# A change to a kernel

A Trainium2 kernel in raw Bass. Each change is traced through the code before it is run; then its result is given, and at the end why.

## The inputs

From the reference program:

~~~python
kernel_name = 'mk_adaln_d1_jaxref_r8_900f2b'
~~~

The reference program's inputs, by name, type and shape:

~~~text
L0_attn_x: float32 [8, 512, 128]
L0_attn_W_in: float32 [384, 128]
L0_attn_W_zxbcdt: float32 [772, 128]
L0_attn_conv_w: float32 [512, 4]
L0_attn_conv_b: float32 [512]
L0_attn_dt_bias: float32 [4]
L0_attn_A_log: float32 [4]
L0_attn_D_param: float32 [4]
L0_attn_norm_pre_w: float32 [128]
L0_attn_norm_gated_w: float32 [256]
L0_attn_W_out: float32 [128, 256]
L0_ffn_w_router: float32 [128, 8]
L0_ffn_w1: float32 [8, 128, 512]
L0_ffn_b1: float32 [8, 512]
L0_ffn_w2: float32 [8, 512, 128]
L0_ffn_b2: float32 [8, 128]
L0_c: float32 [8, 128]
L0_wmod: float32 [128, 768]
~~~

## The kernel

This version passes the check below. Parts that the changes do not touch are left out, as marked.

~~~python
import numpy as np
import concourse.bass as bass
from concourse import mybir
from contextlib import ExitStack
P = 128
F32 = mybir.dt.float32
ALU = mybir.AluOpType
ACT = mybir.ActivationFunctionType
AX = mybir.AxisListType.X
EPS = 1e-5
BIG = 1.0e30
WHOLE = 12582912.0
TOPK = 2
I32, U32 = mybir.dt.int32, mybir.dt.uint32
def wait(eng, sem, value):
    if isinstance(value, int) and value <= 0:
        return
    eng.wait_ge(sem, value)
def slots(eng, n, lag, body):
    for s in range(lag):
        body(s)
    with eng.Fori(lag, n) as s:
        body(s)
    for s in range(n, n + lag):
        body(s)
def few_slots(n, ahead, lag, body):
    for s in range(-ahead, n + lag):
        body(s, s % 2)
def inside(i, n):
    return not isinstance(i, int) or 0 <= i < n
def build(nc, x, W_in, W_z, conv_w, conv_b, dt_bias, A_log, D_param, norm_pre_w, norm_gated_w, W_out,
          w_router, w1, b1, w2, b2, c_in, wmod, consts, out):
    NB, T, D = x.shape
    NC = T // P
    NT = NB * NC
    NX = norm_gated_w.shape[0] // P
    DI = NX * P
    NH = A_log.shape[0]
    HD = DI // NH
    NBLK = NX + 2
    KC = conv_w.shape[1]
    NE, _, HID = w1.shape
    NK = HID // P
    XB0, DT0 = DI, DI + NBLK * P
    assert D == P and T == 512
    NTOK = NB * T
    RING = 32
    AHEAD = 26
    FLY = 8
    EARLY_TILES = 2
    READ = 8
    TK = NT + NE - 1
    TILES = TOPK * TK
    TKP = (TK + READ - 1) // READ * READ
    ROW = 3 * P + 4
    C = layout(NB, NC, NE, TK)
    row_d = nc.dram_tensor("token_rows", [NTOK, 3 * P], F32, kind="Internal").ap()
    sum_d = nc.dram_tensor("half_summed_rows", [TK * P, ROW], F32, kind="Internal").ap()
    mod_d = nc.dram_tensor("modulation_rows", [4, NB, P], F32, kind="Internal").ap()
    with ExitStack() as ctx:
        def sb(name, shape, dt=F32):
            return ctx.enter_context(nc.sbuf_tensor(name, shape, dt))
        def pb(name, shape, dt=F32):
            return ctx.enter_context(nc.psum_tensor(name, shape, dt))
        def sem(name):
            return ctx.enter_context(nc.semaphore(name))
        x_sb = sb("x_sb", [P, NB, NC, P])
# ... lines 68 to 73 left out
        ident, triS, triI = cst[:, 0:P], cst[:, P:2 * P], cst[:, 2 * P:3 * P]
# ... lines 75 to 78 left out
        NR = NE * NK + NBLK + NX + 1 + NB
# ... lines 80 to 92 left out
        modrow = sb("modrow", [NB, 4, P])
# ... lines 94 to 97 left out
        mod = sb("mod", [P, 6, NB])
        gsign = sb("gsign", [NB, 2, P])
        gabs = sb("gabs", [NB, 2, P])
        gaB = sb("gaB", [P, NB, P])
        woB = sb("woB", [P, NB, NX, P])
        gbB = sb("gbB", [P, NB, P])
# ... lines 104 to 106 left out
        rstd = sb("rstd", [P, NT])
        nmr = sb("nmr", [P, NT])
# ... lines 109 to 112 left out
        big = sb("big", [P, 8, T])
        t1, t2, sq, rb = (big[:, i, :] for i in range(4, 8))
        hq = sb("hq", [P, 2, 2, T])
        xbcT = sb("xbcT", [P, 2, NBLK, T])
# ... lines 117 to 143 left out
        ms = sb("ms", [P, 2, 1])
        rg = sb("rg", [P, 2, 1])
        nhalf = sb("nhalf", [P, 1])
        xh2 = [big[:, 2 * i:2 * i + 2, :].rearrange("p b t -> p (b t)") for i in range(2)]
        xm = [big[:, 4 + 2 * i:6 + 2 * i, :].rearrange("p b t -> p (b t)") for i in range(2)]
        h2T = M4
        shB, scB = (xbcT[:, 0, 2 * i:2 * i + 2, :].rearrange("p k (a d) -> p (k a) d", d=P) for i in range(2))
        NP = 2 * NC
        NA = NT * NE
        def part(i, n):
            return hold[:, i:i + n]
        eq, rest, place, where = (part(i * NA, NA).rearrange("p (a e) -> p a e", e=NE) for i in range(4))
# ... lines 156 to 163 left out
        NV = 3
# ... lines 165 to 196 left out
        bank = [pb(f"bank{i}", [P, 512]) for i in range(8)]
        s_cst, s_wts, s_moe = sem("constants_loaded"), sem("weights_loaded"), sem("moe_weights_loaded")
        s_x = [sem(f"x_loaded_{b}") for b in range(NB)]
        s_cst2 = sem("tables_loaded")
        s_one, s_pre, s_prd, s_pra = sem("memsets_done"), sem("prep_pe"), sem("prep_dve"), sem("prep_act")
# ... lines 202 to 204 left out
        s_st, s_stc, s_rs, s_rl2 = sem("stats_part"), sem("stats_done"), sem("rstd_ready"), sem("rstf_step")
# ... lines 206 to 219 left out
        b_sd, b_S, b_Y, b_yo, b_yd, b_ys, b_yz, b_ss = (sem("b_sdec"), sem("b_state"), sem("b_Y"), sem("b_yo"), sem("b_yd"),
                                                        sem("b_ysum"), sem("b_yz"), sem("b_ss"))
        b_ms, b_rg, b_yT, b_yTe, b_O, b_x2 = (sem("b_ms"), sem("b_rg"), sem("b_yT"), sem("b_yT_evac"), sem("b_out"),
                                              sem("b_x2"))
        s_link = sem("softplus_link")
        s_mr2 = sem("mod_rows_product")
        s_mr, s_md, s_mb = sem("mod_rows"), sem("mod_rows_stored"), sem("mod_rows_spread")
        c_nm, c_xh, c_sx, c_xm, c_T, c_ev, c_lg = (sem("c_offsets"), sem("c_normalised"), sem("c_scaled"), sem("c_shifted"),
                                                   sem("c_transposed"), sem("c_columns"), sem("c_logits"))
        c_h2 = [sem(f"c_rows_stored_{g}") for g in range(NB // 2)]
        s_xr, s_gr, s_bl, s_blank = sem("x_rows_stored"), sem("gate_rows_stored"), sem("blank_rows_stored"), sem("blank_ready")
        c_link, c_exi, c_exp = sem("c_link"), sem("c_exp_in"), sem("c_exp")
        c_nv = sem("c_normalised_too")
# ... lines 233 to 241 left out
        HALF = NT * NH // 2
        dt_bank = (5, 6)
        def half(ap, g):
            return ap[:, g * HALF:(g + 1) * HALF]
        def flat(ap):
            return ap[:, :, :].rearrange("p a h -> p (a h)")
        def first_at(b, c, chunk_no):
            return isinstance(b, int) and NC * b + c == chunk_no
        block = ctx.enter_context(nc.Block())
        LAG_Y, LAG_T, LAG_O = 2, 3, 4
        CONV0, CONV1, CONV_T, CONV2 = -7, -6, -5, -4
        def at(b, par, c, lag):
            db, cc = (c - lag) // NC, (c - lag) % NC
            b2 = b + db
            if not inside(b2, NB):
                return None
            return NC * b2 + cc, b2, (par + db) % 2, cc
        EARLY = NBLK
        def late(i):
            return None if i is None or (isinstance(i[0], int) and i[0] < EARLY) else i
        def run_b(slot, drain):
            def batch(b, par):
                for c in range(NC):
                    slot(b, par, c)
# ... lines 266 to 275 left out
        def phase_b(eng, slot, drain):
            for batch in run_b(slot, drain):
                with eng.Fori(1, NB // 2 - 1) as j:
                    batch(2 * j, 0)
                    batch(2 * j + 1, 1)
        def lane(first, i):
            return first + i if 0 <= i < TK else None
        def landed(eng, sems, g):
            if g >= 0:
                eng.wait_ge(sems[g % FLY], 16 * (g // FLY + 1))
        def by_head(ap):
            return ap.rearrange("p (h q) -> p h q", h=NH)
        def per_head(ap, n):
            return ap.unsqueeze(2).broadcast_to([P, NH, n])
        def tokens(ap, b):
            return ap[:, bass.ds(b, 1), :].rearrange("p b t -> p (b t)")
        def chunk(ap, k):
            return ap[:, :, :, :].rearrange("p b c d -> p (b c) d")[:, bass.ds(k, 1), :].rearrange("p a d -> p (a d)")
        @block.sync
        def _(sp):
            for dst, src in ((cst[:, 0:3 * P], consts[:, 0:3 * P]), (rows[R_B1:R_CB, :], b1.rearrange("e (k p) -> (e k) p", p=P)),
# ... lines 297 to 299 left out
                             (rows[R_C:NR, :], c_in)):
                sp.dma_start(dst, src).then_inc(s_cst, 16)
            def x_load(b):
                sp.dma_start(x_sb[:, b, :, :], x[b, :, :].rearrange("(c p) d -> p c d", p=P)).then_inc(s_x[b], 16)
            for b in range(2):
                x_load(b)
# ... lines 306 to 308 left out
                x_load(b)
            sp.dma_start(cst[:, rope.stop:], consts[:, rope.stop:]).then_inc(s_ids, 16)
            sp.wait_ge(s_mr, 1)
            sp.dma_start(mod_d.rearrange("i b d -> b i d"), modrow[:, :, :]).then_inc(s_md, 16)
            sp.wait_ge(s_md, 16)
            for dst, i in ((gaB, 2), (gbB, 3)):
                sp.dma_start(dst[:, :, :], mod_d[i:i + 1, :, :].broadcast_to([P, NB, P])).then_inc(s_gB, 16)
            sp.wait_ge(s_x[NB - 1], 16)
            sp.dma_start(wr[:, 0:NE], w_router).then_inc(s_moe, 16)
            sp.dma_start(wall[:, :, 0:HID], w1.rearrange("e d h -> d e h")).then_inc(s_moe, 16)
            for k in range(NK):
                sp.dma_start(wall[:, :, W2 + k * P:W2 + (k + 1) * P], w2[:, k * P:(k + 1) * P, :].rearrange("e p d -> p e d")
                             ).then_inc(s_moe, 16)
            sp.dma_start(wall[:, :, WB2:], b2.rearrange("(a e) d -> a e d", a=1).broadcast_to([P, NE, P])).then_inc(s_moe, 16)
            def blanks(first, last):
                sp.dma_start(sum_d[first * P:last * P, :].rearrange("(n p) d -> p n d", p=P),
                             blank[:, :].unsqueeze(1).broadcast_to([P, last - first, ROW])).then_inc(s_bl, 16)
            sp.wait_ge(s_blank, 2)
            blanks(0, TK // 2)
            def fetch(b, par):
                wait(sp, b_z, NC * (b - 1))
                sp.dma_start(hq[:, par, 0, :], tokens(hT, b)).then_inc(s_hq[par], 16)
            def x_rows(b):
                sp.wait_ge(b_x2, NC * (b + 1))
                sp.dma_start(row_d[bass.ds(b * T, T), P:2 * P].rearrange("(c p) d -> p c d", p=P),
                             x_sb[:, bass.ds(b, 1), :, :].rearrange("p b c d -> p (b c) d")).then_inc(s_xr, 16)
            for par in range(2):
                sp.wait_ge(a_h, par + 1)
                fetch(par, par)
            sp.wait_ge(s_gB, 32)
            for b in range(NB):
                sp.dma_start(row_d[b * T:(b + 1) * T, 2 * P:3 * P].rearrange("(c p) d -> p c d", p=P),
                             gbB[:, b:b + 1, :].broadcast_to([P, NC, P])).then_inc(s_gr, 16)
            blanks(TK // 2, TK)
            sp.wait_ge(a_h, NB)
            with sp.Fori(1, NB // 2) as j:
                for par in range(2):
                    fetch(2 * j + par, par)
                    x_rows(2 * j + par - 2)
            sp.wait_ge(b_Y, NC * (NB - 1))
            for i, dst in enumerate((shB, scB)):
                sp.dma_start(dst, mod_d[i:i + 1, :, :].broadcast_to([P, NB, P])).then_inc(s_mb, 16)
            for b in (NB - 2, NB - 1):
                x_rows(b)
            for g in range(NB // 2):
                sp.wait_ge(c_xm, 2 * g + 2)
                for i in range(2):
                    b = 2 * g + i
                    sp.dma_start(row_d[b * T:(b + 1) * T, 0:P].rearrange("(c p) d -> p c d", p=P),
                                 xm[g % 2][:, i * T:(i + 1) * T].rearrange("p (c d) -> p c d", d=P)).then_inc(c_h2[g], 16)
            sp.wait_ge(t_tab, 1)
            for n in range(TK):
                e = sp.value_load(t_exp[0:1, n:n + 1], min_val=0, max_val=NE - 1)
# ... lines 362 to 374 left out
        def _(act):
# ... lines 376 to 378 left out
            for dst, src in ((small[:, 0:NH], dt_bias.rearrange("(a h) -> a h", a=1)),
# ... lines 380 to 383 left out
                             (cw[:, :, :], conv_w.rearrange("(k p) t -> p k t", p=P))):
                act.dma_start(dst, src).then_inc(s_wts, 16)
            act.wait_ge(s_prd, 1)
            nc.scalar.activation(siluc[:, 0, :], cols[:, R_C:NR], ACT.Exp, scale=-1.0).then_inc(s_pra, 1)
            act.wait_ge(s_one, 1)
            def rstds(n, part):
                act.wait_ge(s_stc, n)
                nc.scalar.activation(lnv[:, part], mv[:, 1, part], ACT.Ln, bias=eps[:, 0:1]).then_inc(s_rl2, 1)
                act.wait_ge(s_rl2, n)
                nc.scalar.activation(rstd[:, part], lnv[:, part], ACT.Exp, scale=-0.5).then_inc(s_rs, 1)
            rstds(1, slice(0, NT // 2))
            def conv_first(n, j, o):
                act.wait_ge(b_cv, n + 1)
                wait(act, b_cs, n - 3)
                nc.scalar.activation(acc[j], o[:, :], ACT.Identity, scale=cwh[:, j, KC - 1:KC],
                                     bias=cbh[:, j:j + 1]).then_inc(b_acc, 1)
            def dt_exp(g):
                act.wait_ge(s_dv, 5 * g + 2)
                nc.scalar.activation(half(dts[:, 2, :], g), half(dts[:, 1, :], g), ACT.Exp, scale=-1.0).then_inc(s_da, 1)
            def dt_ln(g):
                act.wait_ge(s_dv, 5 * g + 3)
                nc.scalar.activation(half(dts[:, 4, :], g), half(dts[:, 3, :], g), ACT.Ln).then_inc(s_da, 1)
            def dt_decays(g):
                act.wait_ge(s_dp, g + 1)
                nc.scalar.activation(dec[:, :, g * HALF:(g + 1) * HALF], bank[dt_bank[g]][:, 0:3 * HALF].rearrange(
                    "p (i n) -> p i n", i=3), ACT.Exp).then_inc(s_da, 1)
# ... lines 410 to 455 left out
            def slot(b, par, c):
# ... lines 457 to 473 left out
                if i := at(b, par, c, 0):
# ... lines 475 to 477 left out
                    wait(act, b_St, k - 3)
                    nc.scalar.activation(xB[:, cc, :], bank[2][:, 0:DI + P], ACT.Copy).then_inc(b_Te, 1)
                if i := at(b, par, c, LAG_T):
                    k, _, _, cc = i
                    act.wait_ge(b_yT, k + 1)
                    wait(act, b_O, k - 1)
                    nc.scalar.activation(ynT[:, cc % 2, :], bank[6][:, 0:DI], ACT.Copy).then_inc(b_yTe, 1)
                    wait(act, b_ms, k - 1)
                    nc.scalar.activation(junk[:, :], yz[:, cc % 2, :], ACT.Square, scale=float(DI) ** -0.5,
# ... lines 487 to 495 left out
                if i := at(b, par, c, -1):
                    k, _, _, cc = i
                    wait(act, b_L, k - 1)
                    for h in range(NH):
                        ins = nc.scalar.activation(rhsL[cc % 2][:, h * P:(h + 1) * P], triI, ACT.Copy,
                                                   scale=dtA[:, bass.ds(k, 1), h])
                    ins.then_inc(b_rl, 1)
                if i := at(b, par, c, CONV_T):
                    n, _, _, j = i
# ... lines 505 to 507 left out
                if i := late(at(b, par, c, CONV0)):
                    conv_first(i[0], i[3], bank[i[3] % 2])
            act.wait_ge(s_dv, 4)
            def normalised(b):
                g, i = b // 2, b % 2
                act.wait_ge(c_nm, 1 if b < NB - 2 else 2)
                wait(act, c_sx, b - 3)
                for c in range(NC // 2):
                    k = NC * b + c
                    ins = nc.scalar.activation(xh2[g % 2][:, i * T + c * P:i * T + (c + 1) * P], x_sb[:, b, c, :], ACT.Identity,
                                               scale=rstd[:, k:k + 1], bias=nmr[:, k:k + 1])
                ins.then_inc(c_xh, 1)
            def columns(b):
                act.wait_ge(c_T, b + 1)
                wait(act, c_lg, b - 1)
                nc.scalar.activation(h2T[b % 2][:, :], bank[b % 2][:, :], ACT.Copy).then_inc(c_ev, 1)
            def drain(i):
                if i == 0:
                    act.preload_act_table_set("natural_log_exp_and_others")
                if i == 1:
                    rstds(3, slice(0, NT - NP))
                if i >= 2:
                    normalised(i - 2)
            phase_b(act, slot, drain)
            normalised(3)
            rstds(4, slice(NT - NP, NT))
            columns(0)
            normalised(4)
            columns(1)
            normalised(5)
            columns(2)
            normalised(6)
            columns(3)
            normalised(7)
            for b in range(4, NB):
                columns(b)
            act.wait_ge(c_exi, 2)
            nc.scalar.activation(ex, ex, ACT.Exp).then_inc(c_exp, 1)
            act.preload_act_table(ACT.Gelu_apprx_tanh)
            def gelus(first, i):
                if (n := lane(first, i + 1)) is not None:
                    act.wait_ge(e_T, n + 1)
                    wait(act, e_h, n - 1)
                    nc.scalar.activation(xtT[:, n % 2, :], bank[2 + n % 2][:, 0:P], ACT.Copy).then_inc(e_Te, 1)
                if (g := lane(first, i)) is not None:
                    act.wait_ge(e_h, g + 1)
                    wait(act, e_o, g - 1)
                    for k in range(NK):
                        ins = nc.scalar.activation(gT[g % 2][:, k * P:(k + 1) * P], bank[g % 2][:, k * P:(k + 1) * P],
                                                   ACT.Gelu_apprx_tanh, bias=wc[:, g % 3, WB1 + k:WB1 + k + 1])
                    ins.then_inc(e_g, 1)
            for first in (0, TK):
                for i in range(-1, TK):
# ... lines 561 to 647 left out
            def gather(t):
                landed(pool, e_sc, t - RING)
                landed(pool, e_ld, t - FLY)
                nc.gpsimd.indirect_dma_start(xt[t % RING][:, 0:3 * P], None, row_d,
                                             bass.IndirectOffsetOnAxis(src_ix[:, t:t + 1], 0)).then_inc(e_ld[t % FLY], 16)
# ... lines 653 to 670 left out
        def _(dve):
            def stats(b):
                dve.wait_ge(s_x[b], 16)
                for c in range(NC):
                    ins = nc.vector.bn_stats(st6[:, NC * b + c, :], x_sb[:, b, c, :])
                ins.then_inc(s_st, 1)
            def mean_var(n, part, counted):
                dve.wait_ge(s_st, counted)
                me, mo, qe, qo = (st6[:, part, i] for i in (1, 4, 2, 5))
                mean, var, diff, q = (mv[:, i, part] for i in range(4))
                nc.vector.tensor_tensor(mean, me, mo, ALU.add)
                nc.vector.tensor_tensor(diff, me, mo, ALU.subtract)
                nc.vector.tensor_tensor(q, qe, qo, ALU.add).then_inc(s_ag, 1)
                dve.wait_ge(s_ag, 2 * n - 1)
                nc.vector.tensor_scalar(mean, mean, 0.5, None, ALU.mult)
                nc.vector.scalar_tensor_tensor(out=diff, in0=diff, scalar=0.25, in1=diff, op0=ALU.mult, op1=ALU.mult
                                               ).then_inc(s_ag, 1)
                dve.wait_ge(s_ag, 2 * n)
                nc.vector.scalar_tensor_tensor(out=var, in0=q, scalar=1.0 / P, in1=diff, op0=ALU.mult, op1=ALU.add
                                               ).then_inc(s_stc, 1)
                dve.wait_ge(s_stc, n)
            def offsets(n, part, ready):
                dve.wait_ge(s_rs, n)
                nc.vector.scalar_tensor_tensor(out=nmr[:, part], in0=mv[:, 0, part], scalar=-1.0, in1=rstd[:, part],
                                               op0=ALU.mult, op1=ALU.mult).then_inc(ready, 1)
# ... lines 696 to 718 left out
            mean_var(1, slice(0, NT // 2), NB // 2)
            def modulation_rows():
                dve.wait_ge(s_mr2, 1)
                raw = bank[6][0:NB, 0:4 * P].rearrange("p (a d) -> p a d", d=P)
                nc.vector.tensor_copy(modrow[:, 0, :], raw[:, 1, :])
                nc.vector.tensor_scalar(modrow[:, 1, :], raw[:, 2, :], 1.0, None, ALU.add)
                nc.vector.tensor_copy(modrow[:, 2, :], raw[:, 0, :])
                nc.vector.tensor_copy(modrow[:, 3, :], raw[:, 3, :]).then_inc(s_prd, 1)
                dve.wait_ge(s_prd, 7)
                g = modrow[:, 2:4, :]
# ... lines 729 to 733 left out
                dve.wait_ge(s_prd, 9)
                nc.vector.tensor_tensor(g, gabs[:, :, :], gsign[:, :, :], ALU.mult).then_inc(s_mr, 1)
                dve.wait_ge(s_mr, 1)
                nc.vector.sem_inc(s_prd, 1)
            def projection_weights():
                dve.wait_ge(s_pre, 4)
                npw = cols[:, R_NP:R_NP + 1]
                nc.vector.tensor_scalar(wzT[:, 0:DI], bank[3][:, 0:DI], npw, 0.5, ALU.mult, ALU.mult)
                nc.vector.tensor_scalar(wzT[:, DI:4 * P], bank[3][:, DI:4 * P], npw, None, ALU.mult)
                nc.vector.tensor_scalar(wzT[:, 4 * P:DT0], bank[4][:, 0:DT0 - 4 * P], npw, None, ALU.mult)
                nc.vector.tensor_scalar(wdt[:, :], bank[4][:, DT0 - 4 * P:DT0 - 4 * P + NH], npw, None, ALU.mult).then_inc(s_prd, 1)
                nc.vector.tensor_copy(hb[:, :], bank[5][:, 4 * P - 3 * NH:4 * P]).then_inc(s_prd, 1)
                for k in range(NX):
                    ins = nc.vector.tensor_scalar(woT[:, k, :], bank[7][:, k * P:(k + 1) * P], cols[:, R_NG + k:R_NG + k + 1], None,
                                                  ALU.mult)
                ins.then_inc(s_prd, 1)
            def gate_columns():
                dve.wait_ge(s_pre, 5)
                nc.vector.tensor_copy(mod[:, 2, :], bank[7][:, 2 * P:2 * P + NB]).then_inc(s_prd, 1)
            def conv_weights():
                dve.wait_ge(s_pra, 2)
                nc.vector.tensor_scalar(negA[:, :], negA[:, :], -1.0, None, ALU.mult)
                nc.vector.tensor_scalar(cwh[:, :, :], cw[:, :, :], 0.5, None, ALU.mult)
                nc.vector.tensor_scalar(cbh[:, :], cols[:, R_CB:R_NG], 0.5, None, ALU.mult).then_inc(s_prd, 1)
            def normalise(b, xh):
                for c in range(NC if b == 0 else NC - 1):
                    k = NC * b + c
                    ins = nc.vector.tensor_scalar(xh[:, c * P:(c + 1) * P], x_sb[:, b, c, :], mv[:, 0, k:k + 1],
                                                  rstd[:, k:k + 1], ALU.subtract, ALU.mult)
                return ins
            def conv_taps(n, j, o):
                dve.wait_ge(b_acc, n + 1)
                for t in range(1, KC):
                    ins = nc.vector.scalar_tensor_tensor(out=acc[j][:, t:T], in0=o[:, 0:T - t],
                                                         scalar=cwh[:, j, KC - 1 - t:KC - t], in1=acc[j][:, t:T],
                                                         op0=ALU.mult, op1=ALU.add)
                    if t < KC - 1:
                        ins.then_inc(b_tap, 1)
                        dve.wait_ge(b_tap, (KC - 2) * n + t)
                ins.then_inc(b_tp, 1)
            chain = [0]
            def link(ins):
                chain[0] += 1
                ins.then_inc(s_link, 1)
                dve.wait_ge(s_link, chain[0])
            def dt_head(g):
                dve.wait_ge(a_d, NB // 2 * (g + 1))
                v, av = half(dts[:, 0, :], g), half(dts[:, 1, :], g)
                nc.vector.tensor_tensor(v.rearrange("p (a h) -> p a h", h=NH),
                                        bank[dt_bank[g]][:, 3 * P:3 * P + HALF].rearrange("p (a h) -> p a h", h=NH),
                                        hb[:, 0:NH].unsqueeze(1).broadcast_to([P, NT // 2, NH]), ALU.add).then_inc(s_dv, 1)
                dve.wait_ge(s_dv, 5 * g + 1)
                nc.vector.scalar_tensor_tensor(out=av, in0=v, scalar=-1.0, in1=v, op0=ALU.mult, op1=ALU.max).then_inc(s_dv, 1)
            def dt_poly(g):
                u, w, tmp = half(dts[:, 2, :], g), half(dts[:, 3, :], g), half(dts[:, 5, :], g)
                dve.wait_ge(s_da, 3 * g + 1)
                nc.vector.tensor_scalar(w, u, 1.0, None, ALU.add).then_inc(s_dv, 1)
                link(nc.vector.tensor_scalar(tmp, u, -0.25, 1.0 / 3, ALU.mult, ALU.add))
                link(nc.vector.tensor_tensor(tmp, tmp, u, ALU.mult))
                link(nc.vector.tensor_scalar(tmp, tmp, -1.0, 0.5, ALU.mult, ALU.add))
                link(nc.vector.tensor_tensor(tmp, tmp, u, ALU.mult))
                link(nc.vector.tensor_scalar(tmp, tmp, -1.0, 1.0, ALU.mult, ALU.add))
                link(nc.vector.tensor_tensor(tmp, tmp, u, ALU.mult))
            def dt_tail(g):
                v, u, lw, tmp = (half(dts[:, i, :], g) for i in (0, 2, 4, 5))
                dve.wait_ge(s_da, 3 * g + 2)
                link(nc.vector.tensor_tensor(lw, lw, tmp, ALU.subtract))
                link(nc.vector.scalar_tensor_tensor(out=lw, in0=u, scalar=1.0 / 64, in1=lw, op0=ALU.is_ge, op1=ALU.mult))
                link(nc.vector.tensor_tensor(tmp, tmp, lw, ALU.add))
                link(nc.vector.scalar_tensor_tensor(out=half(flat(dt_), g), in0=v, scalar=0.0, in1=tmp, op0=ALU.max, op1=ALU.add))
                if g == 0:
                    dve.wait_ge(s_prd, 15)
                some = slice(g * NT // 2, (g + 1) * NT // 2)
                nc.vector.tensor_tensor(dtA[:, some, :], dt_[:, some, :], negA[:, :].unsqueeze(1).broadcast_to([P, NT // 2, NH]),
                                        ALU.mult).then_inc(s_dv, 1)
            def dt_end(g):
                dve.wait_ge(s_da, 3 * g + 3)
                nc.vector.tensor_tensor(half(flat(dtdec), g), half(flat(dt_), g), half(dec[:, 0, :], g), ALU.mult).then_inc(s_dv, 1)
# ... lines 812 to 857 left out
            def slot(b, par, c):
# ... lines 859 to 880 left out
                if i := at(b, par, c, LAG_Y):
                    k, kb, _, cc = i
                    dve.wait_ge(b_Y, k + 1)
                    wait(dve, b_ys, k)
                    dve.wait_ge(b_xD, k + 1)
# ... lines 886 to 910 left out
                if i := at(b, par, c, LAG_O + 1):
                    k, _, _, cc = i
                    dve.wait_ge(b_x2, k + 1)
                    nc.vector.bn_stats(st6[:, bass.ds(k, 1), :].rearrange("p a m -> p (a m)"),
                                       chunk(x_sb, k)).then_inc(s_st, 1)
            def spread(ap, b):
                return ap[:, b:b + 1, :].broadcast_to([P, NC, P])
            def normal(b):
                g, i = b // 2, b % 2
                dve.wait_ge(c_nm, 1 if b < NB - 2 else 2)
                for c in range(NC // 2, NC):
                    k = NC * b + c
                    ins = nc.vector.tensor_scalar(xh2[g % 2][:, i * T + c * P:i * T + (c + 1) * P], x_sb[:, b, c, :],
                                                  mv[:, 0, k:k + 1], rstd[:, k:k + 1], ALU.subtract, ALU.mult)
                ins.then_inc(c_nv, 1)
            def scale(b):
                g, part = b // 2, slice(b % 2 * T, (b % 2 + 1) * T)
                dve.wait_ge(c_xh, b + 1)
                dve.wait_ge(c_nv, b + 1)
                wait(dve, c_T, b - 3)
                if g > 1:
                    dve.wait_ge(c_h2[g - 2], 32)
                nc.vector.tensor_tensor(xm[g % 2][:, part].rearrange("p (c d) -> p c d", d=P),
                                        xh2[g % 2][:, part].rearrange("p (c d) -> p c d", d=P), spread(scB, b), ALU.mult
                                        ).then_inc(c_sx, 1)
            def shift(b):
                rows_ = xm[b // 2 % 2][:, b % 2 * T:(b % 2 + 1) * T].rearrange("p (c d) -> p c d", d=P)
                dve.wait_ge(c_sx, b + 1)
                nc.vector.tensor_tensor(rows_, rows_, spread(shB, b), ALU.add).then_inc(c_xm, 1)
            def drain(i):
                if i == 0:
                    mean_var(3, slice(0, NT - NP), NB + NT - NP)
                if i == 2:
                    offsets(3, slice(0, NT - NP), c_nm)
                    normal(0)
                if i == 3:
                    dve.wait_ge(s_mb, 32)
                    normal(1)
                    scale(0)
                if i == 4:
                    normal(2)
                    scale(1)
                    shift(0)
            phase_b(dve, slot, drain)
            mean_var(4, slice(NT - NP, NT), NB + NT)
            normal(3)
            scale(2)
            shift(1)
            offsets(4, slice(NT - NP, NT), c_nm)
            for b in range(4, NB):
                normal(b)
                scale(b - 1)
                shift(b - 2)
            scale(NB - 1)
            shift(NB - 2)
            shift(NB - 1)
            nlink = [0]
            def link(ins):
                nlink[0] += 1
                ins.then_inc(c_link, 1)
                return nlink[0]
            def after(n):
                dve.wait_ge(c_link, n)
            def bc(a):
                return a.unsqueeze(2).broadcast_to([P, a.shape[1], NE])
            def per_expert(a, n):
                return a.unsqueeze(1).broadcast_to([P, n, NE])
            lg = bank[2][:, 0:NA].rearrange("p (a e) -> p a e", e=NE)
            def first_max(src, k):
                after(link(nc.vector.tensor_reduce(top[:, k, :], src, AX, ALU.max)))
            def first_of(src, k):
                after(link(nc.vector.tensor_tensor(eq, src, bc(top[:, k, :]), ALU.is_equal)))
                after(link(nc.vector.tensor_tensor(eq, eq, per_expert(desc[:, :], NT), ALU.mult)))
                after(link(nc.vector.tensor_reduce(pick[:, :], eq, AX, ALU.max)))
                nc.vector.tensor_tensor(oh[:, k, :, :], eq, bc(pick[:, :]), ALU.is_equal).then_inc(c_oh, 1)
            def counts(k):
                dve.wait_ge(c_cnt, k + 1)
                nc.vector.tensor_copy(count[:, k, :], bank[4 + 2 * k][:, 0:NA]).then_inc(c_cb, 1)
# ... lines 989 to 1002 left out
            def experts_of(k):
                after(link(nc.vector.scalar_tensor_tensor(out=ends_e[:, k, :], in0=first_e[:, k, :], scalar=1.0 / P,
                                                          in1=tiles_e[:, k, :], op0=ALU.mult, op1=ALU.add)))
                after(link(nc.vector.tensor_tensor(spans, bc(cst[:, C["tile"]]), per_expert(ends_e[:, k, :], TK), ALU.is_ge)))
                after(link(nc.vector.tensor_reduce(in_tile[:, :], spans, AX, ALU.add)))
                nc.vector.tensor_scalar(t_exp[:, k * TKP:k * TKP + TK], in_tile[0:1, :], float(NE - 1), None, ALU.min
                                        ).then_inc(t_tab, 1)
# ... lines 1010 to 1044 left out
            def expert_weights(n):
                k, i = n // TK, n % TK
                if i % READ == 0:
                    dve.load(chosen, t_exp[0:1, k * TKP + i:k * TKP + i + READ])
                e = dve.snap(chosen[i % READ], min_val=0, max_val=NE - 1)
                wait(dve, e_o, n - 2)
                wait(dve, e_b, n - 2)
                some = slice(HID if n < TK else 0, WW)
                nc.vector.tensor_copy(wc[:, n % 3, some], wall[:, bass.ds(e, 1), some].rearrange("p e w -> p (e w)")).then_inc(e_w, 1)
# ... lines 1054 to 1098 left out
        def _(pe):
            pe.wait_ge(s_cst, 16 * 6)
            nc.tensor.transpose(bank[0][:, 0:NR], rows[0:NR, :], ident[0:NR, 0:NR]).then_inc(s_pre, 1)
            def keep_busy(n):
                for _ in range(n):
                    nc.tensor.matmul(bank[1][:, 0:P], ident, ident, start=True, stop=True)
# ... lines 1105 to 1107 left out
            for j in range(2):
                mm = nc.tensor.matmul(bank[5][:, j * NB:(j + 1) * NB], wmod_sb[:, j * P:(j + 1) * P], siluc[:, 1, :],
                                      start=True, stop=True)
            mm.then_inc(s_pre, 1)
            pe.wait_ge(s_win, 16)
            nc.tensor.transpose(bank[2][:, 0:P], win[:, :], ident).then_inc(s_pre, 1)
            nc.tensor.matmul(bank[6][0:NB, 0:4 * P], siluc[:, 1, :], wmod_sb[:, 2 * P:6 * P], start=True, stop=True
                             ).then_inc(s_mr2, 1)
# ... lines 1116 to 1122 left out
            pe.wait_ge(s_prd, 5)
            nc.tensor.matmul(bank[5][:, 4 * P - 3 * NH:4 * P], ones[0:1, :], small[:, :], start=True, stop=True).then_inc(s_pre, 1)
            def conv_proj(n, b, j, o, free):
                wait(pe, b_tp, free)
                nc.tensor.matmul(o[:, :], wzT[:, XB0 + j * P:XB0 + (j + 1) * P], tokens(hT, b),
                                 start=True, stop=True).then_inc(b_cv, 1)
            def decay_sums(g):
                pe.wait_ge(s_dv, 5 * g + 4)
                o = bank[dt_bank[g]]
                for i, m in enumerate((triS, triI, ones[:, :])):
                    mm = nc.tensor.matmul(o[:, i * HALF:(i + 1) * HALF], m, half(flat(dtA), g), start=True, stop=True)
                mm.then_inc(s_dp, 1)
            def phase_a(s, par):
# ... lines 1136 to 1142 left out
                if s == 1:
                    pe.wait_ge(s_mr, 1)
                    pe.wait_ge(s_prd, 13)
                    nc.tensor.transpose(bank[7][:, 2 * P:2 * P + NB], modrow[:, 2, :], ident[0:NB, 0:NB]).then_inc(s_pre, 1)
                if inside(s - 1, NB):
                    pe.wait_ge(a_ev, s)
                    wait(pe, a_t1, s - 1)
# ... lines 1150 to 1184 left out
            def slot(b, par, c):
# ... lines 1186 to 1246 left out
                if i := at(b, par, c, LAG_O):
                    k, kb, kpar, cc = i
                    nxt = at(b, par, c, LAG_T)
                    pe.wait_ge(b_yTe, k + 2 if nxt else k + 1)
                    if not nxt:
                        wait(pe, b_x2, k)
# ... lines 1253 to 1255 left out
                                              start=(i == 0), stop=(i == NX - 1))
                    mm.then_inc(b_O, 1)
            def turn(b):
                pe.wait_ge(c_xm, b + 1)
                wait(pe, c_ev, b - 1)
                for c in range(NC):
                    mm = nc.tensor.transpose(bank[b % 2][:, c * P:(c + 1) * P],
                                             xm[b // 2 % 2][:, b % 2 * T + c * P:b % 2 * T + (c + 1) * P], ident)
                mm.then_inc(c_T, 1)
            def logits(b):
                pe.wait_ge(c_ev, b + 1)
                for c in range(NC):
                    k = NC * b + c
                    mm = nc.tensor.matmul(bank[2][:, k * NE:k * NE + P], h2T[b % 2][:, c * P:(c + 1) * P], wr[:, :],
                                          start=True, stop=True)
                mm.then_inc(c_lg, 1)
            phase_b(pe, slot, lambda i: None)
            pe.wait_ge(s_moe, 16 * 7)
            for b in range(NB + 1):
                if b < NB:
                    turn(b)
                if b > 0:
                    logits(b - 1)
            def count_up(k):
                pe.wait_ge(c_oh, k + 1)
                one = oh[:, k, :, :].rearrange("p a e -> p (a e)")
                for j in range(2):
                    mm = nc.tensor.matmul(bank[4 + 2 * k][:, j * P:(j + 1) * P], one[:, j * P:(j + 1) * P], ones[:, :],
                                          start=True, stop=True)
                mm.then_inc(c_cnt, 1)
                ranks, same = bank[3 + 4 * k], cst[:, C["same"]]
                nc.tensor.matmul(ranks[:, 0:NA], triI, one, start=True, stop=False)
                pe.wait_ge(c_cb, k + 1)
                z = C["zero"].start
                nc.tensor.matmul(ranks[:, 0:NA], count[:, k, 0:P], cst[:, z + P:z + 3 * P], start=False, stop=False)
                nc.tensor.matmul(ranks[:, 0:NA], count[:, k, P:2 * P], cst[:, z:z + 2 * P], start=False, stop=True)
                for j in range(2):
                    mm = nc.tensor.matmul(ranks[:, NA:NA + NE], count[:, k, j * P:(j + 1) * P], same[:, 0:NE],
                                          start=(j == 0), stop=(j == 1))
                mm.then_inc(c_rk, 1)
# ... lines 1296 to 1303 left out
            def value_table():
                for i in range(NT):
                    if i % 8 == 0:
                        pe.wait_ge(t_val, i // 8 + 1)
                    mm = nc.tensor.matmul(bank[6][:, 0:NV * TK], isplace[:, i, :], valued[i // 8][:, i % 8, :, :].rearrange(
                        "p v n -> p (v n)"), start=(i == 0), stop=(i == NT - 1))
                mm.then_inc(t_mm2, 1)
            def experts(first, i):
                if (n := lane(first, i + 1)) is not None:
                    landed(pe, e_l2 if first else e_ld, n - first)
                    wait(pe, e_Te, n - 1)
                    nc.tensor.transpose(bank[2 + n % 2][:, 0:P], xt[n % RING][:, 0:P], ident).then_inc(e_T, 1)
                if (n := lane(first, i)) is not None:
                    pe.wait_ge(e_Te, n + 1)
# ... lines 1318 to 1338 left out
INPUTS = ["x", "W_in", "W_z", "conv_w", "conv_b", "dt_bias", "A_log", "D_param", "norm_pre_w", "norm_gated_w", "W_out",
          "w_router", "w1", "b1", "w2", "b2", "c_in", "wmod"]
NAMES = {"x": "L0_attn_x", "W_in": "L0_attn_W_in", "W_z": "L0_attn_W_zxbcdt", "conv_w": "L0_attn_conv_w",
# ... lines 1342 to 1345 left out
def layout(NB, NC, NE, TK):
    T, parts, at = NC * P, {}, 3 * P
    for name, n in (("cos", T), ("sin", T), ("ids", NB * NC), ("lane", P), ("tile", TK), ("nobody", 1),
                    ("zero", P), ("before", P), ("same", P), ("upto", NE * NE)):
        parts[name] = slice(at, at + n)
        at += n
    parts["all"] = slice(0, at)
    return parts
def constants(NB, T, NE):
    NT, NC = NB * T // P, T // P
    TK = NT + NE - 1
# ... lines 1357 to 1359 left out
    cos = np.tile(np.cos(ang), (P // 4, 1))
    sin = np.tile(np.concatenate([-np.sin(ang), np.sin(ang)]), (P // 8, 1))
    e = np.arange(NE)
    def rows(a):
        return np.broadcast_to(a, (P, a.shape[-1]))
# ... lines 1365 to 1372 left out
def kernel(**inputs):
    import concourse.bacc as bacc
    from concourse.bass_utils import run_bass_kernel_spmd
    nc = bacc.Bacc("TRN2", target_bir_lowering=False, num_devices=1)
    arrays = {n: np.ascontiguousarray(inputs[NAMES[n]]) for n in INPUTS}
    arrays["consts"] = constants(*arrays["x"].shape[:2], arrays["w1"].shape[0])
    args = {n: nc.dram_tensor(n, a.shape, mybir.dt.from_np(a.dtype), kind="ExternalInput").ap() for n, a in arrays.items()}
    out = nc.dram_tensor("out", arrays["x"].shape, F32, kind="ExternalOutput").ap()
    build(nc, out=out, **args)
    r = run_bass_kernel_spmd(nc, [arrays], core_ids=[0])
    return r.results[0]["out"]
~~~

## The check

Each version is built for the chip and then run in the instruction-level simulator with its race detector on. The run must end, and the outputs must be finite and agree with the reference within bounds. A version can fail by a data race, a semaphore race, a deadlock, NaN or inf, wrong values, a read of memory that it has not written, or a refusal by the build. The simulator fills memory that was never written with NaN and refuses most reads of bytes that still belong to an earlier tile.

## Change 1, to the kernel above

~~~diff
--- before.py
+++ after.py
@@ -56,7 +56,7 @@
     C = layout(NB, NC, NE, TK)
     row_d = nc.dram_tensor("token_rows", [NTOK, 3 * P], F32, kind="Internal").ap()
     sum_d = nc.dram_tensor("half_summed_rows", [TK * P, ROW], F32, kind="Internal").ap()
-    mod_d = nc.dram_tensor("modulation_rows", [4, NB, P], F32, kind="Internal").ap()
+    mod_d = nc.dram_tensor("gate_rows", [2, NB, P], F32, kind="Internal").ap()
     with ExitStack() as ctx:
         def sb(name, shape, dt=F32):
             return ctx.enter_context(nc.sbuf_tensor(name, shape, dt))
@@ -144,10 +144,9 @@
         ms = sb("ms", [P, 2, 1])
         rg = sb("rg", [P, 2, 1])
         nhalf = sb("nhalf", [P, 1])
-        xh2 = [big[:, 2 * i:2 * i + 2, :].rearrange("p b t -> p (b t)") for i in range(2)]
-        xm = [big[:, 4 + 2 * i:6 + 2 * i, :].rearrange("p b t -> p (b t)") for i in range(2)]
+        xh2 = [big[:, i, :] for i in range(4)]
+        xm = [big[:, 4 + i, :] for i in range(4)]
         h2T = M4
-        shB, scB = (xbcT[:, 0, 2 * i:2 * i + 2, :].rearrange("p k (a d) -> p (k a) d", d=P) for i in range(2))
         NP = 2 * NC
         NA = NT * NE
         def part(i, n):
@@ -223,9 +222,9 @@
                                               sem("b_x2"))
         s_link = sem("softplus_link")
         s_mr2 = sem("mod_rows_product")
-        s_mr, s_md, s_mb = sem("mod_rows"), sem("mod_rows_stored"), sem("mod_rows_spread")
-        c_nm, c_xh, c_sx, c_xm, c_T, c_ev, c_lg = (sem("c_offsets"), sem("c_normalised"), sem("c_scaled"), sem("c_shifted"),
-                                                   sem("c_transposed"), sem("c_columns"), sem("c_logits"))
+        s_mr, s_md = sem("mod_rows"), sem("mod_rows_stored")
+        c_xm, c_T, c_ev, c_lg, c_bk = (sem("c_rows"), sem("c_transposed"), sem("c_columns"), sem("c_logits"),
+                                       sem("c_turned_back"))
         c_h2 = [sem(f"c_rows_stored_{g}") for g in range(NB // 2)]
         s_xr, s_gr, s_bl, s_blank = sem("x_rows_stored"), sem("gate_rows_stored"), sem("blank_rows_stored"), sem("blank_ready")
         c_link, c_exi, c_exp = sem("c_link"), sem("c_exp_in"), sem("c_exp")
@@ -309,9 +308,9 @@
                 x_load(b)
             sp.dma_start(cst[:, rope.stop:], consts[:, rope.stop:]).then_inc(s_ids, 16)
             sp.wait_ge(s_mr, 1)
-            sp.dma_start(mod_d.rearrange("i b d -> b i d"), modrow[:, :, :]).then_inc(s_md, 16)
+            sp.dma_start(mod_d.rearrange("i b d -> b i d"), modrow[:, 2:4, :]).then_inc(s_md, 16)
             sp.wait_ge(s_md, 16)
-            for dst, i in ((gaB, 2), (gbB, 3)):
+            for dst, i in ((gaB, 0), (gbB, 1)):
                 sp.dma_start(dst[:, :, :], mod_d[i:i + 1, :, :].broadcast_to([P, NB, P])).then_inc(s_gB, 16)
             sp.wait_ge(s_x[NB - 1], 16)
             sp.dma_start(wr[:, 0:NE], w_router).then_inc(s_moe, 16)
@@ -345,17 +344,12 @@
                 for par in range(2):
                     fetch(2 * j + par, par)
                     x_rows(2 * j + par - 2)
-            sp.wait_ge(b_Y, NC * (NB - 1))
-            for i, dst in enumerate((shB, scB)):
-                sp.dma_start(dst, mod_d[i:i + 1, :, :].broadcast_to([P, NB, P])).then_inc(s_mb, 16)
             for b in (NB - 2, NB - 1):
                 x_rows(b)
-            for g in range(NB // 2):
-                sp.wait_ge(c_xm, 2 * g + 2)
-                for i in range(2):
-                    b = 2 * g + i
-                    sp.dma_start(row_d[b * T:(b + 1) * T, 0:P].rearrange("(c p) d -> p c d", p=P),
-                                 xm[g % 2][:, i * T:(i + 1) * T].rearrange("p (c d) -> p c d", d=P)).then_inc(c_h2[g], 16)
+            for b in range(NB):
+                sp.wait_ge(c_xm, b + 1)
+                sp.dma_start(row_d[b * T:(b + 1) * T, 0:P].rearrange("(c p) d -> p c d", p=P),
+                             xm[b % 4].rearrange("p (c d) -> p c d", d=P)).then_inc(c_h2[b // 2], 16)
             sp.wait_ge(t_tab, 1)
             for n in range(TK):
                 e = sp.value_load(t_exp[0:1, n:n + 1], min_val=0, max_val=NE - 1)
@@ -508,39 +502,32 @@
                 if i := late(at(b, par, c, CONV0)):
                     conv_first(i[0], i[3], bank[i[3] % 2])
             act.wait_ge(s_dv, 4)
-            def normalised(b):
-                g, i = b // 2, b % 2
-                act.wait_ge(c_nm, 1 if b < NB - 2 else 2)
-                wait(act, c_sx, b - 3)
-                for c in range(NC // 2):
-                    k = NC * b + c
-                    ins = nc.scalar.activation(xh2[g % 2][:, i * T + c * P:i * T + (c + 1) * P], x_sb[:, b, c, :], ACT.Identity,
-                                               scale=rstd[:, k:k + 1], bias=nmr[:, k:k + 1])
-                ins.then_inc(c_xh, 1)
             def columns(b):
                 act.wait_ge(c_T, b + 1)
-                wait(act, c_lg, b - 1)
-                nc.scalar.activation(h2T[b % 2][:, :], bank[b % 2][:, :], ACT.Copy).then_inc(c_ev, 1)
+                wait(act, c_bk, b - 1)
+                nc.scalar.activation(h2T[b % 2][:, :], bank[b % 2][:, :], ACT.Identity, scale=mod[:, 4, b:b + 1],
+                                     bias=mod[:, 3, b:b + 1]).then_inc(c_ev, 1)
+            def turned_rows(b):
+                act.wait_ge(c_bk, b + 1)
+                if b > 3:
+                    act.wait_ge(c_h2[(b - 4) // 2], 32)
+                nc.scalar.activation(xm[b % 4], bank[3 + 4 * (b % 2)][:, :], ACT.Copy).then_inc(c_xm, 1)
             def drain(i):
                 if i == 0:
                     act.preload_act_table_set("natural_log_exp_and_others")
                 if i == 1:
                     rstds(3, slice(0, NT - NP))
-                if i >= 2:
-                    normalised(i - 2)
+                if i >= 3:
+                    columns(i - 3)
             phase_b(act, slot, drain)
-            normalised(3)
+            turned_rows(0)
+            columns(2)
             rstds(4, slice(NT - NP, NT))
-            columns(0)
-            normalised(4)
-            columns(1)
-            normalised(5)
-            columns(2)
-            normalised(6)
-            columns(3)
-            normalised(7)
-            for b in range(4, NB):
+            for b in range(3, NB):
+                turned_rows(b - 2)
                 columns(b)
+            turned_rows(NB - 2)
+            turned_rows(NB - 1)
             act.wait_ge(c_exi, 2)
             nc.scalar.activation(ex, ex, ACT.Exp).then_inc(c_exp, 1)
             act.preload_act_table(ACT.Gelu_apprx_tanh)
@@ -749,7 +736,7 @@
                 ins.then_inc(s_prd, 1)
             def gate_columns():
                 dve.wait_ge(s_pre, 5)
-                nc.vector.tensor_copy(mod[:, 2, :], bank[7][:, 2 * P:2 * P + NB]).then_inc(s_prd, 1)
+                nc.vector.tensor_copy(mod[:, 2:5, :], bank[7][:, 2 * P:2 * P + 3 * NB].rearrange("p (i b) -> p i b", b=NB)).then_inc(s_prd, 1)
             def conv_weights():
                 dve.wait_ge(s_pra, 2)
                 nc.vector.tensor_scalar(negA[:, :], negA[:, :], -1.0, None, ALU.mult)
@@ -913,57 +900,26 @@
                     dve.wait_ge(b_x2, k + 1)
                     nc.vector.bn_stats(st6[:, bass.ds(k, 1), :].rearrange("p a m -> p (a m)"),
                                        chunk(x_sb, k)).then_inc(s_st, 1)
-            def spread(ap, b):
-                return ap[:, b:b + 1, :].broadcast_to([P, NC, P])
             def normal(b):
-                g, i = b // 2, b % 2
-                dve.wait_ge(c_nm, 1 if b < NB - 2 else 2)
-                for c in range(NC // 2, NC):
+                dve.wait_ge(s_rs, 3 if b < NB - 2 else 4)
+                wait(dve, c_T, b - 3)
+                for c in range(NC):
                     k = NC * b + c
-                    ins = nc.vector.tensor_scalar(xh2[g % 2][:, i * T + c * P:i * T + (c + 1) * P], x_sb[:, b, c, :],
+                    ins = nc.vector.tensor_scalar(xh2[b % 4][:, c * P:(c + 1) * P], x_sb[:, b, c, :],
                                                   mv[:, 0, k:k + 1], rstd[:, k:k + 1], ALU.subtract, ALU.mult)
                 ins.then_inc(c_nv, 1)
-            def scale(b):
-                g, part = b // 2, slice(b % 2 * T, (b % 2 + 1) * T)
-                dve.wait_ge(c_xh, b + 1)
-                dve.wait_ge(c_nv, b + 1)
-                wait(dve, c_T, b - 3)
-                if g > 1:
-                    dve.wait_ge(c_h2[g - 2], 32)
-                nc.vector.tensor_tensor(xm[g % 2][:, part].rearrange("p (c d) -> p c d", d=P),
-                                        xh2[g % 2][:, part].rearrange("p (c d) -> p c d", d=P), spread(scB, b), ALU.mult
-                                        ).then_inc(c_sx, 1)
-            def shift(b):
-                rows_ = xm[b // 2 % 2][:, b % 2 * T:(b % 2 + 1) * T].rearrange("p (c d) -> p c d", d=P)
-                dve.wait_ge(c_sx, b + 1)
-                nc.vector.tensor_tensor(rows_, rows_, spread(shB, b), ALU.add).then_inc(c_xm, 1)
             def drain(i):
                 if i == 0:
                     mean_var(3, slice(0, NT - NP), NB + NT - NP)
+                if i == 1:
+                    normal(0)
                 if i == 2:
-                    offsets(3, slice(0, NT - NP), c_nm)
-                    normal(0)
-                if i == 3:
-                    dve.wait_ge(s_mb, 32)
                     normal(1)
-                    scale(0)
-                if i == 4:
                     normal(2)
-                    scale(1)
-                    shift(0)
             phase_b(dve, slot, drain)
             mean_var(4, slice(NT - NP, NT), NB + NT)
-            normal(3)
-            scale(2)
-            shift(1)
-            offsets(4, slice(NT - NP, NT), c_nm)
-            for b in range(4, NB):
+            for b in range(3, NB):
                 normal(b)
-                scale(b - 1)
-                shift(b - 2)
-            scale(NB - 1)
-            shift(NB - 2)
-            shift(NB - 1)
             nlink = [0]
             def link(ins):
                 nlink[0] += 1
@@ -1143,7 +1099,10 @@
                 if s == 1:
                     pe.wait_ge(s_mr, 1)
                     pe.wait_ge(s_prd, 13)
-                    nc.tensor.transpose(bank[7][:, 2 * P:2 * P + NB], modrow[:, 2, :], ident[0:NB, 0:NB]).then_inc(s_pre, 1)
+                    for i, r in enumerate((2, 0, 1)):
+                        mm = nc.tensor.transpose(bank[7][:, 2 * P + i * NB:2 * P + (i + 1) * NB], modrow[:, r, :],
+                                                 ident[0:NB, 0:NB])
+                    mm.then_inc(s_pre, 1)
                 if inside(s - 1, NB):
                     pe.wait_ge(a_ev, s)
                     wait(pe, a_t1, s - 1)
@@ -1256,11 +1215,10 @@
                                               start=(i == 0), stop=(i == NX - 1))
                     mm.then_inc(b_O, 1)
             def turn(b):
-                pe.wait_ge(c_xm, b + 1)
+                pe.wait_ge(c_nv, b + 1)
                 wait(pe, c_ev, b - 1)
                 for c in range(NC):
-                    mm = nc.tensor.transpose(bank[b % 2][:, c * P:(c + 1) * P],
-                                             xm[b // 2 % 2][:, b % 2 * T + c * P:b % 2 * T + (c + 1) * P], ident)
+                    mm = nc.tensor.transpose(bank[b % 2][:, c * P:(c + 1) * P], xh2[b % 4][:, c * P:(c + 1) * P], ident)
                 mm.then_inc(c_T, 1)
             def logits(b):
                 pe.wait_ge(c_ev, b + 1)
@@ -1269,13 +1227,26 @@
                     mm = nc.tensor.matmul(bank[2][:, k * NE:k * NE + P], h2T[b % 2][:, c * P:(c + 1) * P], wr[:, :],
                                           start=True, stop=True)
                 mm.then_inc(c_lg, 1)
-            phase_b(pe, slot, lambda i: None)
-            pe.wait_ge(s_moe, 16 * 7)
-            for b in range(NB + 1):
-                if b < NB:
-                    turn(b)
-                if b > 0:
-                    logits(b - 1)
+            def turn_back(b):
+                wait(pe, c_xm, b - 1)
+                for c in range(NC):
+                    mm = nc.tensor.transpose(bank[3 + 4 * (b % 2)][:, c * P:(c + 1) * P], h2T[b % 2][:, c * P:(c + 1) * P], ident)
+                mm.then_inc(c_bk, 1)
+            def drain(i):
+                if i == 1:
+                    pe.wait_ge(s_moe, 16 * 7)
+                if i >= 2:
+                    turn(i - 2)
+            phase_b(pe, slot, drain)
+            for b in range(NB - 2):
+                logits(b)
+                if b:
+                    turn(b + 2)
+                turn_back(b)
+            logits(NB - 2)
+            logits(NB - 1)
+            turn_back(NB - 2)
+            turn_back(NB - 1)
             def count_up(k):
                 pe.wait_ge(c_oh, k + 1)
                 one = oh[:, k, :, :].rearrange("p a e -> p (a e)")
~~~

### Trace

1. The hunks in order.
   - `mod_d` shrinks to two rows.
   - `xh2` and `xm` become four slots each, `big[:, 0..3]` and `big[:, 4..7]`; `shB` and `scB` go.
   - `s_mb`, `c_nm`, `c_xh`, `c_sx` go; `c_bk` comes.
   - SP stores only `modrow[:, 2:4]`, drops the spread loads, and stores `xm[b % 4]` per batch.
   - ACT: `normalised` goes; `columns` applies scale and bias; `turned_rows` reads banks 3 and 7 and writes `xm`.
   - DVE: `gate_columns` fills `mod[:, 2:5]`; `normal` takes all four chunks; `scale`, `shift` and offsets 3 and 4 go.
   - PE: three transposes into bank 7; `turn` reads `xh2` and starts inside the drain; `turn_back` is new.

2. Modulation columns. `enumerate((2, 0, 1))` puts gate, shift and scale+1 at bank 7 columns 256, 264 and 272 when NB is 8. The copy of 24 columns gives `mod[:, 2]` gate, `mod[:, 3]` shift and `mod[:, 4]` scale+1. `columns` uses `scale=mod[:, 4, b:b + 1]` and `bias=mod[:, 3, b:b + 1]`, which matches ScalarE's func(scale*in+bias). `pe.wait_ge(s_mr, 1)` orders the modrow reads. `gate_columns` waits `s_pre` 5, and only the last transpose increments. The operands are [P,1] in SBUF, legal.

3. `mod_d`: store rows 2:4 as two rows, then `gaB` reads 0 and `gbB` reads 1. `s_md` 16 sits between them. The dropped rows 0 and 1 had as printed readers only the removed `shB`/`scB` loads.

4. Do the drain trips match? The passing ACT code ran `normalised(i - 2)` and then `normalised(3)`, so i runs 0 to 4. New ACT: columns 0 and 1 in the drain, then `columns(2)`, then 3 to 7. PE: turns 0, 1, 2 in the drain; the loop gives turn(3) at b=1 through turn(7) at b=5. Every turn, column, logit and turn_back occurs once, in order.

5. Deadlock, by hand.
   - DVE drain 1: `normal(0)` waits `s_rs` 3, from `rstds(3)` in ACT drain 1, which needs `s_stc` 3 from DVE drain 0.
   - PE drain 2: turn(0) waits `c_nv` 1. ACT drain 3: columns(0) waits `c_T` 1. PE drain 4: turn(2) waits `c_ev` 1.
   - `turned_rows(0)` waits `c_bk` 1: logits(0) needs `c_ev` 1, then turn_back(0). columns(2) needs `c_T` 3 and `c_bk` 1.
   - Middle, b=3 on ACT: turned_rows(1) needs `c_bk` 2; PE at b=1 does logits(1) with `c_ev` 2, turn(3) with `c_nv` 4 and `c_ev` 2, then turn_back(1). normal(3) needs only `s_rs` 3.
   - `normal(6)` needs `s_rs` 4 from `rstds(4)`, placed before the ACT loop, after `mean_var(4)` on DVE.
   - Last: turn_back(7) waits `c_xm` 6, given by turned_rows(5) at b=7. No cycle appears.

6. Buffer reuse. `xh2`: normal(4) waits `c_T` 1, so turn(0) has read slot 0. `h2T[0]`: columns(2) waits `c_bk` 1; logits(0) precedes turn_back(0) on PE, and matmuls complete in program order. `xm`: turned_rows(4) waits `c_h2[0]` 32, both stores of that semaphore; turned_rows(7) waits `c_h2[1]`. `mean_var(3)` covers chunks 0 to 23, batches 0 to 5, matching `3 if b < NB - 2 else 4`.

7. Banks 0 and 1 in the drain. turn(0) needs `c_nv` 1, which DVE raises after the last `conv_taps`, which itself waited for ACT's `b_acc`. VectorE is strict FIFO, so these conv reads precede the turn. Other phase-b users of these banks, of `M4`, of `big` and of bank 3 lie in the omitted part of slot, and are not guessed.

8. Banks 3 and 7 between successive turn_backs. turn_back(2) writes bank 3 after `wait(pe, c_xm, b - 1)` with b=2, that is 1, so turned_rows(0) has read bank 3. turn_back(6) waits 5, covering turned_rows(4); turn_back(7) waits 6, covering turned_rows(5). These uses are ordered.

9. Who uses banks 3 and 7 next? `count_up`: `ranks, same = bank[3 + 4 * k], cst[:, C["same"]]`, so k=0 writes bank 3 and k=1 writes bank 7. Is turned_rows(6), the last ACT read of bank 3, finished by then? `count_up(0)` waits `c_oh` 1 before its first matmuls to bank 4, and `triI` into `ranks` follows with no further wait; `c_cb` is waited only after that write.

10. What does `c_oh` 1 imply? DVE raises it at the end of `first_of`, which reads the logits in bank 2. Those are announced by `c_lg` 8, incremented by logits(7). The PE order is `logits(NB - 2)`, `logits(NB - 1)`, `turn_back(NB - 2)`, `turn_back(NB - 1)`: logits(7) comes before turn_back(6). So DVE's chain can begin before turn_back(6), and holds no ACT event after columns(7) in the printed helpers. In ACT order `columns(7)` precedes turned_rows(6) and turned_rows(7).

11. Does another printed wait close it? PE's highest `c_xm` wait is 6, in turn_back(7). Counts 7 and 8 are waited for only by SP, for row stores. `c_exp` follows turned_rows(7) on ACT, but `count_up` does not wait for it, and the exponent needs the top values, with the first pick possible before it. The old banks 3 and 7 had no such ACT reader here, so the unchanged `count_up` had nothing to wait for. Some omitted lines of the router on DVE and PE could hold another wait; none is printed.

12. Consequence. ACT may be copying bank 3 while PE writes bank 3 from partition 0 with `start=True`; likewise bank 7. The Trainium skill's PSUM page states that TensorE writes and ScalarE reads of one bank and quadrant must be kept apart by semaphores, and that the hardware does not arbitrate. In time, several DVE instructions stand between, while turned_rows(6) also waits for the `c_h2[1]` DMA stores, so actual overlap is uncertain; absence of ordering is what a race detector examines.

13. Weighing. The arithmetic, counts and slot reuse hold. The fault is turned_rows(6) against `count_up(0)` on bank 3, and turned_rows(7) against `count_up(1)` on bank 7, unordered by any printed line. The forecast is a data race, with the reservation that an omitted wait could order them.

Verdict before the run: it fails with a data race (chance of passing: 33 in 100).

### Result

The version failed with a data race.

~~~text
PsumBankConflict: PSUM bank conflict (core 0): PE WRITE(bank3) and the earlier Activation READ(bank3) both use PSUM bank 3, partitions 0-31, and nothing orders them: the earlier instruction is Activation instruction #543 and engine PE is only synchronized with Activation instructions through #542.
Prior Instruction I-2225 : ACT Activation wait:S[c_rows_stored_1]>=32 out=[dt.float32@big_set+3072:[[4096, 128], [1, 512]]] in=[dt.float32@bank3_set:[[512, 128], [1, 512]], 0, 1, 0] func=ActivationFunctionType.Copy  update:S[c_rows]++1
Current Instruction I-8388 :  PE Matmult out=[dt.float32@bank3_set:[[512, 128], [1, 256]]] in=[dt.float32@hold_set+1024:[[8192, 128], [1, 256]], dt.float32@cst_set+256:[[2056, 128], [1, 128]]] start_tensor_calc=True stop_tensor_calc=False tile_size=(128, 128) tile_position=(0, 0) 
~~~

## Trying a fix

Steps 9 to 12 found it: Activation #543, waiting on `c_rows_stored_1`, is `turned_rows(6)` reading bank 3; the PE Matmult is `ranks` of `count_up(0)`, synchronized only through #542. The repair must make `count_up(k)` wait for `c_xm` 7, then 8, covering bank 7 too.

~~~diff
--- before.py
+++ after.py
@@ -1250,4 +1250,5 @@
             def count_up(k):
                 pe.wait_ge(c_oh, k + 1)
+                pe.wait_ge(c_xm, NB - 1 + k)
                 one = oh[:, k, :, :].rearrange("p a e -> p (a e)")
                 for j in range(2):
~~~

With NB at 8, `c_xm` 7 follows `turned_rows(6)` and 8 follows `turned_rows(7)`, so both `ranks` writes come after the last ACT read of their bank. Both `turn_back` calls precede the waits on PE, and the needed `c_h2[1]` stores do not depend on `count_up`, so no cycle appears. The risk is a later reuse of `big` or `M4` in omitted lines, which the first fault could have hidden. A pass is more likely than not. Chance of passing: 77 in 100.

The patched version passed the check.

The run confirms that the patched version passes, though it was not run on a chip. The patch cures the fault for bank 3, and orders bank 7, which no run tested alone. It adds more order than needed: at the top of `count_up` the wait also holds back the matmuls into `bank[4 + 2 * k]`, which share no bank with `turned_rows`. It could stand just before the `triI` matmul. The change's own parts all stay.

## Why change 1 failed

The Trainium skill's PSUM page gives the rule that decides the case: the hardware does not arbitrate a bank, so a TensorE write and a ScalarE read of one bank and quadrant need a semaphore between them. A collision raises an error, and colliding reads mostly get wrong data. A chip has the same missing order; no run shows whether the two accesses overlap in time there.

Before the change no printed ACT copy read bank 3 or bank 7 at this point.

The trace in hindsight. Steps 9 to 11 decided it, and they hold: `count_up(0)` reaches bank 3 on `c_oh` alone, logits(7) precedes turn_back(6), and the top `c_xm` wait on PE is 6. Six increments cover turned_rows(0) to turned_rows(5), so batch 6 is open.

Step 7 set aside the users of these banks in left-out lines; no run checked it alone, though the patched version passes with those lines unchanged. Step 11's reservation about an unseen wait is settled for bank 3: none orders that pair. The second pair, turned_rows(7) against bank 7, was not named by the message; the patched version orders it through the wait for 8.

To carry over. When a change adds a late reader of a PSUM bank, find the next access by another engine to the same bank and quadrant, also in later, unchanged code. Then check whether some chain of waits orders it after that read itself, not only after an earlier event on the reader's engine.
